# A change to a kernel

A Trainium2 kernel in raw Bass. Each change is traced through the code before it is run; then its result is given, and at the end why.

## The inputs

From the reference program:

~~~python
kernel_name = 'mk_gnn_resnorm_d4_gnn_r16_f038f3'
~~~

The reference program's inputs, by name, type and shape:

~~~text
x: float32 [6250, 32]
src: int32 [200000]
dst: int32 [200000]
edge_attr_32: float32 [200000, 32]
edge_weight: float32 [200000]
L1_gnn_lin0_w: float32 [32, 32]
L1_gnn_lin0_b: float32 [32]
L1_gnn_en1_w: float32 [128, 32]
L1_gnn_en1_b: float32 [128]
L1_gnn_en2_w: float32 [1024, 128]
L1_gnn_en2_b: float32 [1024]
L1_gnn_conv_bias: float32 [32]
L1_gnn_gru_wih: float32 [96, 32]
L1_gnn_gru_whh: float32 [96, 32]
L1_gnn_gru_bih: float32 [96]
L1_gnn_gru_bhh: float32 [96]
L2_gnn_weight: float32 [32, 32]
L2_gnn_bias: float32 [32]
~~~

## The kernel

This version passes the check below. Parts that the changes do not touch are left out, as marked.

~~~python
from contextlib import ExitStack, contextmanager
import concourse.bass as bass
from concourse import mybir
from concourse.alu_op_type import AluOpType as ALU
F32 = mybir.dt.float32
BF16 = mybir.dt.bfloat16
F16 = mybir.dt.float16
I32 = mybir.dt.int32
U32 = mybir.dt.uint32
ACT = mybir.ActivationFunctionType
AX = mybir.AxisListType.X
P = 128
NODES, D, EDGES, K = 6250, 32, 200000, 128
EQ, ET = 125, 1600
NQ, NM = 98, 64
WN = 8
NC = NM // WN
NB, PW = 4, 16
HI, LO = 49, 16
NW = HI * LO
TC, L, BODIES = 16, 4, 38
TP = L * TC * BODIES
TS = TC // 2
JC, JBODIES = 8, 49
JT = L * JC * JBODIES
RING = 64
AT = TS + 1
EC, BATCHES = 8, L * BODIES
OQ, OC = 128, 19
PAD = TP - (EDGES - 1) // P - NW
GATE = 4 * D
META = 5
ROW = META + D
STEPS0, STEPS1, ALPHA, EPS = 3, 6, 0.9, 1e-5
# ... lines 35 to 40 stand in the diff
@contextmanager
def phase(nc, *names):
    with ExitStack() as ctx:
        sems = [ctx.enter_context(nc.semaphore(n)) for n in names]
        with nc.Block() as block:
            yield (block, *sems)
        nc.gpsimd.dma_reset()
        for s in sems:
            nc.gpsimd.sem_clear(s)
        nc.all_engine_barrier()
class Chain:
    def __init__(self, eng, sem, base=0):
        self.eng, self.sem, self.base, self.n = eng, sem, base, 0
    def __call__(self, ins):
        self.n += 1
        ins.then_inc(self.sem, 1)
        self.eng.wait_ge(self.sem, self.base + self.n)
def peeled(eng, count, ahead=1, behind=0):
    yield from range(ahead)
    with eng.Fori(ahead, count - behind) as i:
        yield i
    yield from range(count - behind, count)
def is_first(i):
    return isinstance(i, int) and i == 0
def is_last(i, count):
    return isinstance(i, int) and i == count - 1
def wait_after_first(eng, sem, value):
    if not is_first(value):
        eng.wait_ge(sem, value)
def hold(eng, sem):
    eng.sem_inc(sem, 1)
class Mem:
    pass
def load_nodes(sp, dst, dram, sem):
    sp.dma_start(dst[0:FULL, :], dram[0:FULL * NM, :].rearrange("(q m) f -> q (m f)", m=NM)).then_inc(sem, 16)
    sp.dma_start(dst[FULL:FULL + 1, 0:REST * D],
                 dram[FULL * NM:NODES, :].rearrange("(q m) f -> q (m f)", q=1)).then_inc(sem, 16)
# ... lines 78 to 80 left out
        def _(sp):
            sp.dma_start(m.src[:, :], src.rearrange("(q t) -> q t", t=ET)).then_inc(edges_in, 16)
            sp.dma_start(m.dst[:, :], dst.rearrange("(q t) -> q t", t=ET)).then_inc(edges_in, 16)
            sp.dma_start(m.wcol[:, :], weight.rearrange("(q t) -> q t", t=ET)).then_inc(edges_in, 16)
            sp.wait_ge(edges_in, 48)
        @block.gpsimd
        def _(pool):
            nc.gpsimd.iota(m.iota_i[:, :], [[1, NW]], base=0, channel_multiplier=0).then_inc(iotas, 1)
            nc.gpsimd.iota(m.pcol_i[:, :], [[1, 1]], base=0, channel_multiplier=1).then_inc(iotas, 1)
# ... lines 90 to 170 left out
        def _(act):
            for k in range(8):
                act.wait_ge(turned, k + 1)
                nc.scalar.activation(m.rows_t[:, k, :], m.ps_g[0:RT, k % 4, 0:4 * EQ], ACT.Copy).then_inc(copied, 1)
# ... lines 175 to 251 left out
        attr_in, scattered, win_in = (attr_a, attr_b), (scat_a, scat_b), (win_a, win_b)
# ... lines 253 to 369 left out
        def _(act):
            with act.Fori(0, SBODIES) as i:
                for h in range(2):
                    act.wait_ge(added, i * 2 + h + 1)
                    nc.scalar.activation(m.start_sb[h], m.ps_start, ACT.Copy).then_inc(started, 1)
# ... lines 375 to 378 left out
        rows_in, (meta_kept, masked, degs, deg_sb), deg_out, held_sp = sems[0:4], sems[4:8], sems[8:12], sems[12]
# ... lines 380 to 433 left out
def close_up_sources(nc, m):
    with phase(nc, "numbers", "counted", "turned", "turned_sb", "placed", "summed", "moved", "reached", "totalled",
# ... lines 436 to 438 left out
        def _(sp):
            sp.wait_ge(rounded, 3)
            sp.dma_start(m.need_dram.unsqueeze(0), m.need_i[:, :]).then_inc(kept, 16)
            sp.wait_ge(kept, 16)
            sp.dma_start(m.need_at[:, :], m.need_dram.rearrange("(i k) -> i k", k=L)).then_inc(kept, 16)
            sp.wait_ge(kept, 32)
        @block.gpsimd
        def _(pool):
            nc.gpsimd.iota(m.rows_i[:, :], [[1, JT]], base=0, channel_multiplier=0).then_inc(numbers, 1)
# ... lines 448 to 473 left out
        def _(pe):
# ... lines 475 to 480 left out
            for ch in range(OC):
                mm = nc.tensor.matmul(m.ps_need, m.ones[:, :], m.reached[:, ch, :], start=(ch == 0), stop=(ch == OC - 1))
            mm.then_inc(totalled, 1)
            turn_chunk(0)
            for ch in range(OC):
# ... lines 486 to 489 left out
                for b in range(4):
                    mm = nc.tensor.matmul(m.ps_g[:, b, 0:JT // 4], m.src_turned[ch % 2],
# ... lines 492 to 495 left out
        def _(act):
            for ch in range(OC):
                act.wait_ge(turned, ch + 1)
                if ch >= 2:
                    act.wait_ge(summed, ch - 1)
                nc.scalar.activation(m.src_turned[ch % 2], m.ps_s2[ch % 2][0:OQ, 0:P], ACT.Copy).then_inc(turned_sb, 1)
def owner_of(own, c):
    return own.rearrange("t (q c) -> t c q", c=NC)[:, c, :]
def own_tiles(nc, m, dve, own, named, used):
    for ch in range(OC):
        if ch >= 2:
            dve.wait_ge(used, ch - 1)
        nc.vector.tensor_scalar(own[ch % 2], m.iota[0:OQ, :], m.win_of[:, ch:ch + 1], None, ALU.is_equal).then_inc(named, 1)
def node_degrees(nc, m):
    with phase(nc, "deg_in", "named", "summed", "copied", "rooted", "own") as (
            block, deg_in, named, summed, copied, rooted, own):
        @block.sync
        def _(sp):
            for j in range(3):
                sp.dma_start(m.deg_t[:, :, j * WN:(j + 1) * WN],
                             m.deg_dram[j, :].rearrange("(ch t n) -> t ch n", t=OQ, n=WN)).then_inc(deg_in, 16)
        @block.tensor
        def _(pe):
            pe.wait_ge(deg_in, 48)
            for ch in range(OC):
                pe.wait_ge(named, ch + 1)
                for c in range(NC):
                    mm = nc.tensor.matmul(m.ps_degree[:, c * 3 * WN:(c + 1) * 3 * WN], owner_of(m.own_e[ch % 2], c),
                                          m.deg_t[:, ch, :], start=(ch == 0 and c == 0), stop=(ch == OC - 1),
                                          skip_group_check=True)
                mm.then_inc(summed, 1)
        @block.vector
        def _(dve):
# ... lines 529 to 531 left out
            dve.wait_ge(summed, OC)
            psd = m.ps_degree.rearrange("q (c j n) -> q c j n", c=NC, j=3)
            per = lambda x: x.rearrange("q (c n) -> q c n", c=NC)
            do(V.tensor_copy(per(m.deg_w), psd[:, :, 0, :]))
            do(V.tensor_scalar(m.positive, m.deg_w, 0.0, 2.0 ** 15, ALU.is_gt, ALU.mult))
            do(V.tensor_scalar_max(m.deg_w, m.deg_w, 1e-38))
# ... lines 538 to 543 stand in the diff
                do(V.reciprocal(x, x))
            do(V.tensor_tensor(m.inv_w, m.deg_w, m.positive, ALU.mult))
        @block.scalar
        def _(act):
            act.wait_ge(copied, 1)
# ... lines 549 to 554 stand in the diff
    _, places = nc.values_load_multi_w_load_instructions(
        table, engines=[engine], min_val=0, max_val=(RING - 1) * D,
        skip_runtime_bounds_check_because="place_windows keeps every place within the ring and every block below JT // JC")
    return places
def gather_rows(nc, m, pool, got, landed, room, held):
    for b in range(JT // JC):
        if b >= RING // JC:
            pool.wait_ge(room, b - RING // JC + 1)
            hold(pool, held)
        elif b >= L:
            pool.wait_ge(landed, b - L + 1)
            hold(pool, held)
        for t in range(JC):
            row = b * JC + t
            nc.gpsimd.indirect_dma_start(
                m.xg_ring[:, row % RING * D:(row % RING + 1) * D], None, m.node_dram,
                bass.IndirectOffsetOnAxis(ap=m.src_c[:, row:row + 1], axis=0)).then_inc(got[b % L], 16)
def count_blocks(nc, m, sp, got, landed, copied, room):
    for i in peeled(sp, JBODIES):
        if not is_first(i):
            table = bass.at_runtime_partition(m.need_at[0:1, 0:L], i - 1)
            _, need = nc.values_load_multi_w_load_instructions(
                table, engines=[mybir.EngineType.SP], min_val=0, max_val=2 * L * BODIES - 1,
                skip_runtime_bounds_check_because="close_up_sources keeps every number between 0 and that of the last half batch")
        for j in range(L):
            sp.wait_ge(got[j], i * 16 * JC + 16 * JC)
            sp.sem_inc(landed, 1)
            if not is_first(i):
                sp.wait_ge(copied, (need[j] & 511) + 1)
                sp.sem_inc(room, 1)
def conv_pass(nc, m, after):
    U = TC // 2
    with phase(nc, "got_a", "got_b", "got_c", "got_d", "eh_a", "eh_b", "st_a", "st_b", "st_c", "st_d", "landed", "room",
               "copied", "masked", "twinned", "made", "summed", "g_done", "g_sb", "s_sb", "grouped", "pj_sb", "folded",
               "out_sb", "held_dve", "held_pool") as (block, *sems):
        got, eh_in, stored = sems[0:4], sems[4:6], sems[6:10]
        (landed, room, copied, masked, twinned, made, summed, g_done, g_sb, s_sb, grouped, pj_sb, folded, out_sb,
         held_dve, held_pool) = sems[10:26]
        def skewed(eng, *steps, tail=None, behind=0):
# ... lines 594 to 608 left out
        def _(pool):
            gather_rows(nc, m, pool, got, landed, room, held_pool)
        @block.sync
        def _(sp):
            count_blocks(nc, m, sp, got, landed, copied, room)
        @block.vector
        def _(dve):
            V = nc.vector
            dve.sem_inc(made, 2 * L)
            def meta(n, word):
                return m.meta_t[:, bass.ds(n * TC * 3, TC * 3)].rearrange("s (t r) -> s t r", r=3)[:, :, word]
            def prepare(i, n, h):
# ... lines 621 to 628 left out
                for q in range(2):
                    places = ring_rows(nc, m, mybir.EngineType.DVE, i, h, q)
# ... lines 631 to 709 left out
            def copy_sums(i, n, h):
                act.wait_ge(summed, n + 1 + L)
                act.wait_ge(folded, n + 1)
                for j in range(4):
                    rows = slice(D * j, D * (j + 1))
                    nc.scalar.activation(m.s_diag[h][rows, :, j, :],
                                         m.ps_s[rows, :, j, :], copy).then_inc(s_sb, 1)
# ... lines 717 to 744 left out
def plain_pass(nc, m, weight, after, encode=None):
    per = 2 if weight is not None else 1
    with phase(nc, "got_a", "got_b", "got_c", "got_d", "st_a", "st_b", "st_c", "st_d", "landed", "room", "copied", "masked",
               "summed", "s_sb", "folded", "out_sb", "held_act", "held_pool", "attr_a", "attr_b", "eh_a", "eh_b", "unpacked",
               "turned", "turned_sb", "encoded", "biased", "relu") as (block, *sems):
        got, stored, (landed, room, copied, masked, summed, s_sb, folded, out_sb, held_act, held_pool) = (
            sems[0:4], sems[4:8], sems[8:18])
        attr_in, eh_out, (unpacked, turned, turned_sb, encoded, biased, relu) = sems[18:20], sems[20:22], sems[22:28]
# ... lines 753 to 767 left out
        def _(pool):
            gather_rows(nc, m, pool, got, landed, room, held_pool)
        @block.sync
        def _(sp):
            count_blocks(nc, m, sp, got, landed, copied, room)
# ... lines 773 to 809 left out
        def _(dve):
# ... lines 811 to 813 left out
            def meta(n, word):
                return m.meta_t[:, bass.ds(n * TC * 3, TC * 3)].rearrange("s (t r) -> s t r", r=3)[:, :, word]
# ... lines 816 to 823 left out
            def copy_sums(i, n, h):
                dve.wait_ge(summed, n + 1 + L)
                dve.wait_ge(folded, n + 1)
                for j in range(4):
                    rows = slice(D * j, D * (j + 1))
                    V.tensor_copy(m.s_diag[h][rows, :, j, :],
                                  m.ps_s[rows, :, j, :]).then_inc(s_sb, 1)
            def copy_out(i, n, h):
                dve.wait_ge(folded, n + 1 + L)
                wait_after_first(dve, stored[h], i * 16)
                V.tensor_copy(m.part[h], m.ps_out).then_inc(out_sb, 1)
# ... lines 835 to 854 left out
            if encode is not None:
                dve.sem_inc(unpacked, 2)
                dve.sem_inc(turned_sb, 1)
                dve.sem_inc(biased, 2)
                dve.sem_inc(relu, 1)
# ... lines 860 to 863 left out
        def _(pe):
            mm = nc.tensor.matmul
            pe.sem_inc(summed, L)
            pe.sem_inc(folded, L)
            def sum_and_project(i, n, h):
                pe.wait_ge(copied, 2 * n + 2)
                pe.wait_ge(masked, n * per + per)
                pe.wait_ge(s_sb, n * 4 + 1)
# ... lines 872 to 874 left out
                s.then_inc(summed, 1)
                pe.wait_ge(s_sb, n * 4 + 5)
                pe.wait_ge(out_sb, n + 1)
                mm(m.ps_out, m.s[h], after, start=True, stop=True).then_inc(folded, 1)
            def turn_rows(i, n, h):
# ... lines 880 to 884 left out
                mt.then_inc(turned, 1)
# ... lines 886 to 889 left out
                    me = mm(m.ps_eh[h % 2][:, g, :], m.attr_t[h % 2][:, g * P:(g + 1) * P], m.en1[:, :], start=True, stop=True)
                me.then_inc(encoded, 1)
            if encode is not None:
                pe.sem_inc(turned, 2)
                pe.sem_inc(encoded, 2)
# ... lines 895 to 900 stand in the diff
        bounds = (0, 5, 10, 15, OC)
        @block.sync
        def _(sp):
            parts = m.part_dram.rearrange("(ch t n) o -> t ch (n o)", t=OQ, n=WN)
            for j in range(4):
                a, b = bounds[j], bounds[j + 1]
                sp.dma_start(m.parts[:, a:b, :], parts[:, a:b, :]).then_inc(parts_in[j], 16)
        @block.vector
        def _(dve):
            own_tiles(nc, m, dve, m.own_p, named, agg)
        @block.tensor
        def _(pe):
            for ch in range(OC):
# ... lines 914 to 916 left out
                for c in range(NC):
                    mm = nc.tensor.matmul(m.agg_of[c], owner_of(m.own_p[ch % 2], c), m.parts[:, ch, :],
                                          start=(ch == 0 and c % 2 == 0), stop=(ch == OC - 1),
                                          skip_group_check=True)
                mm.then_inc(agg, 1)
            pe.wait_ge(agg, OC)
def by_node(x, rows=NM):
    return x.unsqueeze(2).broadcast_to([NQ, rows, D])
def by_feature(x, rows=NM):
    return x[:, 0:D].unsqueeze(1).broadcast_to([NQ, rows, D])
def feats(x):
    return x.rearrange("q (m f) -> q m f", f=D)
def layer_norm(nc, m, do, to_act, from_act, x, y):
    V = nc.vector
# ... lines 931 to 948 left out
def load_everything(nc, m, x, w):
    with phase(nc, "cleared", "loaded") as (block, cleared, loaded):
        @block.vector
        def _(dve):
            do = Chain(dve, cleared)
            for t in (m.x, m.en1, m.lin0, m.gru_i, m.gru_h):
                do(nc.vector.memset(t, 0.0))
        @block.sync
        def _(sp):
# ... lines 958 to 963 left out
            def spread(x, rows, times):
# ... lines 965 to 974 left out
            for j in range(4):
                rows = slice(D * j, D * (j + 1))
# ... lines 977 to 986 left out
        def _(dve):
            do = Chain(dve, own)
            V = nc.vector
            do(V.tensor_tensor(m.gate_b[:, 0:2 * D], m.bias_i[:, 0:2 * D], m.bias_h[:, 0:2 * D], ALU.add))
            do(V.tensor_copy(m.gate_b[:, 2 * D:3 * D], m.bias_i[:, 2 * D:3 * D]))
            do(V.tensor_copy(m.gate_b[:, 3 * D:GATE], m.bias_h[:, 2 * D:3 * D]))
def propagate(nc, m):
    def scaled_state(src):
        with phase(nc, "ready", "stored", "own") as (block, ready, stored, own):
            @block.vector
            def _(dve):
                do = Chain(dve, own)
                do(nc.vector.tensor_tensor(feats(m.y), feats(src), by_node(m.inv_w), ALU.mult))
                dve.sem_inc(ready, 1)
            @block.sync
# ... lines 1002 to 1008 stand in the diff
            def _(dve):
                V = nc.vector
                do = Chain(dve, own)
                do(V.tensor_scalar_mul(m.y, m.x, 1.0 - ALPHA))
                for c in range(NB):
                    part = slice(c * PW * D, (c + 1) * PW * D)
# ... lines 1015 to 1018 left out
                do(V.tensor_tensor(feats(m.y), feats(m.h), by_node(m.inv_w), ALU.mult))
                dve.sem_inc(ready, 1)
            @block.sync
            def _(sp):
                store_nodes(sp, m, m.y, ready, stored)
# ... lines 1024 to 1030 stand in the diff
    with phase(nc, "to_act", "from_act", "own") as (block, to_act, from_act, own):
        @block.vector
        def _(dve):
            layer_norm(nc, m, Chain(dve, own), to_act, from_act, m.x, m.h)
        @block.scalar
        def _(act):
            root_for_norm(nc, m, act, to_act, from_act)
def turn(nc, m, pe, x, out_i, turned, turned_sb):
    for c in range(NB):
# ... lines 1040 to 1042 left out
        for j in range(4):
            mm = nc.tensor.transpose(m.ps_s2[s % 2][:, j * NQ:(j + 1) * NQ], x[:, (4 * c + j) * P:(4 * c + j + 1) * P],
                                     m.ident[0:NQ, 0:NQ])
        mm.then_inc(turned, 1)
def copy_turned(nc, m, act, out, out_i, turned, turned_sb):
    for c in range(NB):
        s = out_i * NB + c
        act.wait_ge(turned, s + 1)
        nc.scalar.activation(out[:, 4 * c:4 * c + 4, :], m.ps_s2[s % 2][:, 0:4 * NQ].rearrange("p (j q) -> p j q", q=NQ),
                             ACT.Copy).then_inc(turned_sb, 1)
def first_state(nc, m):
    with phase(nc, "turned", "turned_sb", "out_ps", "biased", "ready", "stored") as (
            block, turned, turned_sb, out_ps, biased, ready, stored):
        @block.tensor
        def _(pe):
            turn(nc, m, pe, m.x, 0, turned, turned_sb)
            pe.wait_ge(turned_sb, NB)
            for c in range(NB):
                for j in range(4):
                    mm = nc.tensor.matmul(m.agg[c][:, j * P:(j + 1) * P], m.turned_m[:, 4 * c + j, :], m.lin0,
                                          start=True, stop=True)
            mm.then_inc(out_ps, 1)
        @block.scalar
        def _(act):
            copy_turned(nc, m, act, m.turned_m, 0, turned, turned_sb)
            act.wait_ge(biased, NB)
            nc.scalar.activation(m.h, m.h, ACT.Relu).then_inc(ready, 1)
        @block.vector
        def _(dve):
            dve.wait_ge(out_ps, 1)
            for c in range(NB):
                nc.vector.tensor_tensor(feats(m.h[:, c * PW * D:(c + 1) * PW * D]), feats(m.agg[c]),
                                        by_feature(m.lin0_b, PW), ALU.add).then_inc(biased, 1)
        @block.sync
        def _(sp):
            store_nodes(sp, m, m.h, ready, stored)
def gru(nc, m):
    gates = m.gates.rearrange("q (m g) -> q m g", g=GATE)
    part = lambda j: gates[:, :, j * D:(j + 1) * D]
    with phase(nc, "biased", "relu", "turned", "turned_sb", "gate_ps", "gate_sb", "sig", "pre_n", "tanh",
# ... lines 1083 to 1085 left out
        def _(dve):
# ... lines 1087 to 1103 left out
            dve.sem_inc(ready, 1)
        @block.scalar
        def _(act):
# ... lines 1107 to 1115 left out
            nc.scalar.activation(part(2), part(2), ACT.Tanh).then_inc(tanh, 1)
# ... lines 1117 to 1129 left out
        def _(sp):
            store_nodes(sp, m, m.h, ready, stored)
def convolve(nc, m):
    first_state(nc, m)
    with nc.Fori(0, STEPS1):
        conv_pass(nc, m, m.en2_b)
# ... lines 1136 to 1154 stand in the diff
            V = nc.vector
            do = Chain(dve, own)
            for c in range(NB):
                do(V.tensor_tensor(feats(m.h[:, c * PW * D:(c + 1) * PW * D]), feats(m.agg[c]),
                                   by_node(m.inv_in[:, c * PW:(c + 1) * PW], PW), ALU.mult))
            do(V.tensor_tensor(feats(m.h), feats(m.h), by_feature(m.b2), ALU.add))
            do(V.tensor_scalar_max(m.h, m.h, 0.0))
# ... lines 1162 to 1178 stand in the diff
        @block.sync
        def _(sp):
            sp.dma_start(out[0:FULL * NM, :].rearrange("(q m) f -> q (m f)", m=NM),
                         m.x[0:FULL, :]).then_inc(stored, 16)
            sp.dma_start(out[FULL * NM:NODES, :].rearrange("(q m) f -> q (m f)", q=1),
                         m.x[FULL:FULL + 1, 0:REST * D]).then_inc(stored, 16)
            sp.wait_ge(stored, 32)
def build(nc, x, src, dst, attr, weight, w, out):
    m = Mem()
    with ExitStack() as whole:
        def make(stack):
            def sb(name, shape, dt=F32, halves=0):
                if halves:
                    return [stack.enter_context(nc.sbuf_tensor(f"sb_{name}{i}", shape, dt))[:] for i in range(halves)]
                return stack.enter_context(nc.sbuf_tensor(f"sb_{name}", shape, dt))[:]
            return sb
        sb = make(whole)
        dram = lambda name, shape, dt=F32: nc.dram_tensor(name, shape, dt, kind="Internal").ap()
        m.slots = dram("slots", [P * TP, ROW])
        m.eh_dram = dram("eh", [P, TP * K])
        m.node_dram = dram("node_rows", [NQ * NM, D])
        m.part_dram = dram("parts", [TP * WN, D])
        m.deg_dram = dram("degree_parts", [3, TP * WN])
        m.row_dram = dram("window_counts", [NW])
# ... lines 1203 to 1208 stand in the diff
        m.agg = [banks4[0:NQ, c, :] for c in range(NB)]
        m.agg_of = [banks4[0:NQ, c // 2, (c % 2) * WN * D:(c % 2 + 1) * WN * D] for c in range(NC)]
        m.ps_pair = [banks4[:, b, :].rearrange("k (t i n) -> k t i n", t=2, n=WN) for b in range(4)]
        m.ps_s = banks_s[:, 0, 0:TC * WN].rearrange("p (a j n) -> p a j n", j=4, n=WN)
        m.ps_out = banks_s[:, 1, 0:D]
# ... lines 1214 to 1217 left out
        m.ps_count = banks_s[0:HI, 0, 0:ST * LO]
        m.ps_src = banks_s[0:NQ, 1, 0:NM]
        m.ps_base = [banks4[0:EQ, b, 0:ST * LO] for b in range(2)]
        m.ps_start = banks4[0:HI, 2, 0:ST * LO]
        m.ps_turn = banks_p[:, 0, 0:EC * D]
# ... lines 1223 to 1228 stand in the diff
        m.ring_at, m.need_at = sb("ring_at", [BODIES, 2 * L * AT], I32), sb("need_at", [JBODIES, L], I32)
# ... lines 1230 to 1237 stand in the diff
            m.meta = sb("meta", [EQ, ET * META])
            m.pcol = sb("pcol", [P, 1])
            m.before = sb("before", [P, P])
            m.zero_b = sb("zero_b", [1, P], BF16)
            m.count, m.starts, m.total = sb("count", [HI, ST * LO]), sb("starts", [HI, ST * LO]), sb("total", [HI, LO])
# ... lines 1243 to 1264 left out
                m.win_row = sb("win_row", [EQ, ST * EQ], F16, halves=2)
# ... lines 1266 to 1268 left out
                m.ahead, m.win_now = sb("ahead", [EQ, ST], halves=2), sb("win_now", [EQ, ST], halves=2)
# ... lines 1270 to 1272 left out
                m.rows = sb("rows", [EQ, ST, ROW], halves=2)
# ... lines 1274 to 1279 left out
        sb = make(whole)
        m.src_c, m.meta_t = sb("src_c", [P, JT], U32), sb("meta_t", [P, TP * 3])
        m.mask = sb("mask", [P, TC, WN], halves=L)
        eh = sb("eh_sb", [P, 2, TC * K])
        m.eh = [eh[:, h] for h in range(2)]
        m.en1, m.en1_b = sb("en1", [P, 4 * K]), sb("en1_b", [P, 4 * K])
        m.x, m.h, m.y = (sb(n, [NQ, NM * D]) for n in ("x_sb", "h_sb", "y_sb"))
        m.en2, m.en2_b, m.w2 = sb("en2", [K, D, D]), sb("en2_b", [P, D]), sb("w2", [P, D])
# ... lines 1288 to 1292 left out
        with ExitStack() as encode:
            sb = make(encode)
            m.src_t = sb("src_t", [P, TP])
            m.rows_i, m.rows_f = sb("rows_i", [P, JT], I32), sb("rows_f", [P, JT])
            m.ones, m.reached = sb("ones", [OQ, 1]), sb("reached", [OQ, OC, JT // JC])
            m.need_f, m.need_i = sb("need_f", [1, JT // JC]), sb("need_i", [1, JT // JC], I32)
            m.into, m.src_turned = sb("into", [OQ, JT], halves=2), sb("src_turned", [OQ, P], halves=2)
            m.rowin = sb("rowin", [P, TC * ROW], halves=L)
# ... lines 1301 to 1313 stand in the diff
        m.s_diag = sb("s", [P, TC // 4, 4, WN], halves=L)
# ... lines 1315 to 1321 stand in the diff
        spare = spread[:, 0:32 * NQ].rearrange("p (a g q) -> p a g q", a=2, q=NQ)
        m.turned_m, m.turned_h = spare[:, 0], spare[:, 1]
        with phase(nc, "own") as (block, own):
            @block.vector
            def _(dve):
                do = Chain(dve, own)
                for x in m.s:
                    do(nc.vector.memset(x, 0.0))
# ... lines 1330 to 1334 left out
def kernel(x, src, dst, edge_attr_32, edge_weight, L1_gnn_lin0_w, L1_gnn_lin0_b, L1_gnn_en1_w, L1_gnn_en1_b,
# ... lines 1336 to 1342 left out
    def put(name, a):
        arrays[name] = np.ascontiguousarray(a)
        return nc.dram_tensor(name, arrays[name].shape, mybir.dt.from_np(arrays[name].dtype), kind="ExternalInput").ap()
# ... lines 1346 to 1359 left out
~~~

## The check

Each version is built for the chip and then run in the instruction-level simulator with its race detector on. The run must end, and the outputs must be finite and agree with the reference within bounds. A version can fail by a data race, a semaphore race, a deadlock, NaN or inf, wrong values, a read of memory that it has not written, or a refusal by the build. The simulator fills memory that was never written with NaN and refuses most reads of bytes that still belong to an earlier tile.

## Change 1, to the kernel above

~~~diff
--- before.py
+++ after.py
@@ -35,6 +35,10 @@
 ST, SBODIES = 16, 50
 HT, HBODIES = 40, 20
 RT = ET // 16
+BLOCKS = NQ * NM // P
+CODES, CELLS = BLOCKS * WN, BLOCKS * P
+SLOTS, THIRDS, HOTS = NW // LO, 3, 4
+CB, CHUNKS = 7, 14
 FULL = NODES // NM
 REST = NODES - FULL * NM
 assert EQ * ET == EDGES and TP >= EDGES // P + NW and JT * P >= EDGES and JT % 4 == 0 and OQ * OC == TP and NW == NQ * NC and 2 * EC == TC and NB * PW == NM
@@ -538,6 +542,8 @@
             do(V.tensor_scalar_add(per(m.inv_self), psd[:, :, 1, :], 1.0))
             do(V.tensor_scalar_max(per(m.inv_in), psd[:, :, 2, :], 1.0))
             do(V.tensor_scalar_max(m.inv_out, m.deg_out[:, :], 1.0))
+            do(V.tensor_copy(per(m.own_edges), psd[:, :, 2, :]))
+            do(V.tensor_tensor(per(m.own_edges), per(m.own_edges), psd[:, :, 1, :], ALU.subtract))
             dve.sem_inc(copied, 1)
             dve.wait_ge(rooted, 4)
             for x in (m.deg_w, m.inv_self, m.inv_in, m.inv_out):
@@ -549,6 +555,65 @@
             nc.scalar.activation(m.deg_w, m.deg_w, ACT.Sqrt, scale=2.0 ** 30).then_inc(rooted, 1)
             for x in (m.inv_self, m.inv_in, m.inv_out):
                 nc.scalar.activation(x, x, ACT.Sqrt).then_inc(rooted, 1)
+def name_cells(nc, m):
+    T = L * TC
+    with phase(nc, "filled", "win_out", "win_in", "placed", "coded") as (block, filled, win_out, win_in, placed, coded):
+        @block.sync
+        def _(sp):
+            sp.wait_ge(filled, 2)
+            sp.dma_start(m.win_dram.rearrange("(a b) -> a b", a=TC), m.filling[:, :]).then_inc(win_out, 16)
+            sp.wait_ge(win_out, 16)
+            sp.dma_start(m.win_dram[2 * TC:2 * TC + TP].rearrange("(ch t) -> t ch", t=OQ), m.win_of[:, :],
+                         allow_slow_non_contiguous=True).then_inc(win_out, 16)
+            sp.wait_ge(win_out, 32)
+            sp.dma_start(m.all_win[0:BODIES, 0:T],
+                         m.win_dram[2 * TC:2 * TC + TP].rearrange("(i e) -> i e", e=T)).then_inc(win_in, 16)
+            ends = m.win_dram.rearrange("(b e) -> b e", e=TC)[:, TC - 1:TC]
+            for k in range(2):
+                sp.dma_start(m.all_win[:, T + k * L:T + k * L + L],
+                             ends[1 - k:1 - k + BATCHES + L, :].rearrange("(i g) e -> i (g e)", g=L),
+                             allow_slow_non_contiguous=True).then_inc(win_in, 16)
+            sp.wait_ge(win_in, 48)
+        @block.vector
+        def _(dve):
+            V = nc.vector
+            V.memset(m.filling[:, :], float(NW - 1)).then_inc(filled, 1)
+            V.memset(m.all_win[:, :], float(NW - 1)).then_inc(filled, 1)
+            meta = m.meta_t.rearrange("s (t r) -> s t r", r=3)
+            code = m.meta_t.bitcast(F16).rearrange("s (t r) -> s t r", r=6)
+            step = Chain(dve, coded)
+            step(V.tensor_copy(m.cell_i[:, :], m.src_t[:, :]))
+            step(V.tensor_scalar(m.cell_j[:, :], m.cell_i[:, :], 7, 3, ALU.logical_shift_right, ALU.logical_shift_left))
+            step(V.tensor_copy(m.cell[:, :], m.cell_j[:, :]))
+            step(V.tensor_tensor(m.cell[:, :], m.cell[:, :], meta[:, :, 0], ALU.add))
+            step(V.tensor_tensor(m.cell[:, :], m.cell[:, :], meta[:, :, 2], ALU.mult))
+            step(V.tensor_scalar_add(code[:, :, 4], m.cell[:, :], -1.0))
+            step(V.tensor_scalar(m.cell_j[:, :], m.cell_i[:, :], P - 1, None, ALU.bitwise_and))
+            step(V.tensor_copy(code[:, :, 5], m.cell_j[:, :]))
+            step(V.tensor_copy(m.codes[:, :], m.iota[:, 0:CODES]))
+            do = Chain(dve, placed)
+            dve.wait_ge(win_in, 48)
+            do(V.tensor_scalar_min(m.all_win[:, :], m.all_win[:, :], float(NW - 1)))
+            do(V.tensor_copy(m.all_i[:, :], m.all_win[:, :]))
+            do(V.tensor_scalar(m.all_slot[:, :], m.all_i[:, :], 4, 0xffff, ALU.logical_shift_right, ALU.bitwise_and))
+            do(V.tensor_copy(m.slot[:, :], m.all_slot[:, :]))
+            do(V.tensor_scalar(m.all_i[:, :], m.all_i[:, :], LO - 1, 3, ALU.bitwise_and, ALU.logical_shift_left))
+            do(V.tensor_copy(m.all_win[:, :], m.all_i[:, :]))
+            done = m.slot[:, T:T + L]
+            flush = m.flush_f.rearrange("i (g k) -> i g k", k=3)
+            do(V.tensor_tensor(flush[:, :, 2], m.slot[:, T + L:T + 2 * L], done, ALU.is_gt))
+            do(V.tensor_scalar_add(done, done, 1.0))
+            do(V.tensor_scalar_mul(flush[:, :, 1], done, float(P)))
+            do(V.tensor_scalar_mul(m.third[:, :], m.slot[:, :], 43.0))
+            do(V.tensor_copy(m.all_i[:, :], m.third[:, :]))
+            do(V.tensor_scalar(m.all_i[:, :], m.all_i[:, :], 7, 0xffff, ALU.logical_shift_right, ALU.bitwise_and))
+            do(V.tensor_copy(m.third[:, :], m.all_i[:, :]))
+            do(V.scalar_tensor_tensor(m.third[:, :], m.third[:, :], -float(THIRDS), m.slot[:, :], ALU.mult, ALU.add))
+            do(V.tensor_scalar_mul(m.third[:, :], m.third[:, :], float(CELLS)))
+            do(V.tensor_copy(flush[:, :, 0], m.third[:, T:T + L]))
+            do(V.tensor_copy(m.flush_at[:, :], m.flush_f[:, :]))
+            do(V.tensor_tensor(m.third[:, 0:T], m.third[:, 0:T], m.all_win[:, 0:T], ALU.add))
+            do(V.tensor_copy(m.place_at[:, :], m.third[0:BODIES, 0:T]))
 def ring_rows(nc, m, engine, i, h, q):
     first = (2 * h + q) * AT
     table = bass.at_runtime_partition(m.ring_at[0:1, first:first + AT], i)
@@ -895,6 +960,221 @@
                 skewed(pe, (turn_rows, 0), (encode_rows, 1), (sum_and_project, 0))
             else:
                 skewed(pe, (sum_and_project, 0))
+def adjacency_pass(nc, m):
+    with phase(nc, "win_in", "kept", "cleared") as (block, win_in, kept, cleared):
+        @block.sync
+        def _(sp):
+            sp.dma_start(m.win_row, m.win_dram[2 * TC:2 * TC + TP].unsqueeze(0).broadcast_to([P, TP])).then_inc(win_in, 16)
+            sp.wait_ge(win_in, 16)
+        @block.vector
+        def _(dve):
+            V = nc.vector
+            V.memset(m.keep[:, 0:1], 0.0).then_inc(kept, 1)
+            dve.wait_ge(win_in, 16)
+            V.tensor_tensor(m.keep[:, 1:TP], m.win_row[:, 1:TP], m.win_row[:, 0:TP - 1], ALU.is_equal).then_inc(kept, 1)
+            dve.wait_ge(kept, 2)
+            V.memset(m.cells, 0.0).then_inc(cleared, 1)
+            dve.wait_ge(cleared, 1)
+    with phase(nc, "got_a", "got_b", "got_c", "got_d", "st_a", "st_b", "st_c", "st_d", "landed", "room", "copied", "masked",
+               "summed", "s_sb", "folded", "out_sb", "held_act", "held_pool", "coded", "hot", "tabled", "added", "flushed_a", "flushed_b") as (
+            block, *sems):
+        got, stored = sems[0:4], sems[4:8]
+        (landed, room, copied, masked, summed, s_sb, folded, out_sb, held_act, held_pool, coded, hot, tabled, added,
+         *flushed) = sems[8:24]
+        def skewed(eng, *steps):
+            for i in peeled(eng, BODIES, ahead=2):
+                for h in range(L):
+                    for f, lag in steps:
+                        if h >= lag:
+                            f(i, i * L + h - lag, h - lag)
+                        elif not is_first(i):
+                            f(i - 1, i * L + h - lag, h - lag + L)
+            for late in range(max(lag for _, lag in steps)):
+                for f, lag in steps:
+                    if lag > late:
+                        h = L + late - lag
+                        f(BODIES - 1, (BODIES - 1) * L + h, h)
+        @block.gpsimd
+        def _(pool):
+            gather_rows(nc, m, pool, got, landed, room, held_pool)
+        @block.sync
+        def _(sp):
+            count_blocks(nc, m, sp, got, landed, copied, room)
+        @block.scalar
+        def _(act):
+            def flush(i, b, h):
+                table = bass.at_runtime_partition(m.flush_at[0:1, 3 * h:3 * h + 3], i)
+                _, (third, row, done) = nc.values_load_multi_w_load_instructions(
+                    table, engines=[mybir.EngineType.Activation], min_val=0, max_val=SLOTS * P,
+                    skip_runtime_bounds_check_because="name_cells keeps the third below THIRDS * CELLS and the row below (SLOTS + 1) * P")
+                act.wait_ge(added, b * TC)
+                act.dma_start(m.cells_dram[bass.ds(row, P), :], m.cells[:, bass.ds(third, CELLS)],
+                              cond=done).then_inc(flushed[h % 2], 16)
+            def copy_rows(i, n, h):
+                for q in range(2):
+                    places = ring_rows(nc, m, mybir.EngineType.Activation, i, h, q)
+                    if q == 0:
+                        act.wait_ge(summed, n + 1)
+                        hold(act, held_act)
+                    act.wait_ge(landed, (places[TS] & 255) + 1)
+                    hold(act, held_act)
+                    for t in range(TS):
+                        c = nc.scalar.activation(m.xs[h][:, (q * TS + t) * D:(q * TS + t + 1) * D],
+                                                 m.xg_ring[:, bass.ds(places[t], D)], ACT.Copy)
+                    c.then_inc(copied, 1)
+            def copy_sums(i, n, h):
+                act.wait_ge(summed, n + 1 + L)
+                act.wait_ge(folded, n + 1)
+                for j in range(4):
+                    rows = slice(D * j, D * (j + 1))
+                    nc.scalar.activation(m.s_diag[h][rows, :, j, :],
+                                         m.ps_s[rows, :, j, :], ACT.Copy).then_inc(s_sb, 1)
+            def copy_out(i, n, h):
+                act.wait_ge(folded, n + 1 + L)
+                wait_after_first(act, stored[h], i * 16)
+                nc.scalar.activation(m.part[h], m.ps_out, ACT.Copy).then_inc(out_sb, 1)
+                act.wait_ge(out_sb, n + 2)
+                act.dma_start(m.part_dram[bass.ds(n * TC * WN, TC * WN), :], m.part[h]).then_inc(stored[h], 16)
+            def copy_and_flush(i, n, h):
+                copy_rows(i, n, h)
+                if not (is_first(i) and h == 0):
+                    flush(i, n, h)
+            skewed(act, (copy_and_flush, 0), (copy_sums, 1), (copy_out, 2))
+            flush(BODIES, BATCHES, 0)
+            act.wait_ge(flushed[1], 8 * BATCHES)
+            act.dma_start(m.cells_dram[0:P, :], m.cells[:, 0:CELLS]).then_inc(flushed[1], 16)
+            act.wait_ge(flushed[0], 8 * BATCHES)
+            act.wait_ge(flushed[1], 8 * BATCHES + 16)
+            for h in range(L):
+                act.wait_ge(stored[h], BODIES * 16)
+        @block.vector
+        def _(dve):
+            V = nc.vector
+            def meta(n, word):
+                return m.meta_t[:, bass.ds(n * TC * 3, TC * 3)].rearrange("s (t r) -> s t r", r=3)[:, :, word]
+            def cells_from(place):
+                return m.cells[:, bass.ds(place, CELLS)].rearrange("p (s x) -> p s x", x=P)[:, :, 0:WN]
+            def masks(i, n, h):
+                dve.wait_ge(summed, n + 1)
+                V.tensor_tensor(m.mask[h], meta(n, 0).unsqueeze(2).broadcast_to([P, TC, WN]),
+                                m.node1[:, :].unsqueeze(1).broadcast_to([P, TC, WN]), ALU.is_equal).then_inc(masked, 1)
+                dve.wait_ge(masked, n * 2 + 1)
+                V.tensor_tensor(m.mask[h], m.mask[h], meta(n, 1).unsqueeze(2).broadcast_to([P, TC, WN]),
+                                ALU.mult).then_inc(masked, 1)
+            def add_cells(i, n, h):
+                table = bass.at_runtime_partition(m.place_at[0:1, h * TC:(h + 1) * TC], i)
+                _, places = nc.values_load_multi_w_load_instructions(
+                    table, engines=[mybir.EngineType.DVE], min_val=0, max_val=(THIRDS - 1) * CELLS + (LO - 1) * WN,
+                    skip_runtime_bounds_check_because="name_cells keeps every place within the thirds")
+                codes = m.meta_t.bitcast(F16)[:, bass.ds(n * TC * 6, TC * 6)].rearrange("s (t r) -> s t r", r=6)
+                V.tensor_copy(m.code[h % 2].rearrange("s (t k) -> s t k", k=2), codes[:, :, 4:6]).then_inc(coded, 1)
+                dve.wait_ge(coded, n + 1)
+                def name(t):
+                    if t >= HOTS:
+                        dve.wait_ge(tabled, n * TC + t - HOTS + 1)
+                    V.tensor_scalar(m.hot_row[t % HOTS], m.codes[:, 0:P], m.code[h % 2][:, 2 * t + 1:2 * t + 2], None,
+                                    ALU.is_equal).then_inc(hot, 1)
+                    V.tensor_scalar(m.hot_code[t % HOTS], m.codes[:, :], m.code[h % 2][:, 2 * t:2 * t + 1], None,
+                                    ALU.is_equal).then_inc(hot, 1)
+                def add(t):
+                    dve.wait_ge(tabled, n * TC + t + 1)
+                    if not (is_first(i) and h == 0 and t == 0):
+                        dve.wait_ge(added, n * TC + t)
+                    here = cells_from(places[t])
+                    V.scalar_tensor_tensor(here, here, m.keep[:, bass.ds(n * TC + t, 1)], m.ps_cells[t % HOTS],
+                                           ALU.mult, ALU.add).then_inc(added, 1)
+                ahead = HOTS - 1
+                for t in range(ahead):
+                    name(t)
+                if not (is_first(i) and h < 2):
+                    dve.wait_ge(flushed[1 - h % 2], 8 * n - 8 * (h % 2))
+                for t in range(TC):
+                    if t + ahead < TC:
+                        name(t + ahead)
+                    add(t)
+            skewed(dve, (masks, 0), (add_cells, 0))
+        @block.tensor
+        def _(pe):
+            mm = nc.tensor.matmul
+            pe.sem_inc(summed, L)
+            pe.sem_inc(folded, L)
+            def sum_rows(i, n, h):
+                pe.wait_ge(copied, 2 * n + 2)
+                pe.wait_ge(masked, n * 2 + 2)
+                if not (is_first(i) and h == 0):
+                    pe.wait_ge(s_sb, n * 4)
+                for a in range(TC // 4):
+                    s = mm(m.ps_s[:, a, :, :], m.xs[h][:, a * P:(a + 1) * P], m.mask[h][:, 4 * a:4 * a + 4, :],
+                           start=True, stop=True)
+                s.then_inc(summed, 1)
+            def project(i, n, h):
+                pe.wait_ge(s_sb, n * 4 + 4)
+                if not (is_first(i) and h == 0):
+                    pe.wait_ge(out_sb, n)
+                mm(m.ps_out, m.s[h], m.fold, start=True, stop=True).then_inc(folded, 1)
+            def table_cells(i, n, h):
+                for t in range(TC):
+                    pe.wait_ge(hot, n * 2 * TC + 2 * t + 2)
+                    if not (is_first(i) and h == 0 and t < HOTS):
+                        pe.wait_ge(added, n * TC + t - HOTS + 1)
+                    mm(m.ps_cells[t % HOTS], m.hot_row[t % HOTS], m.hot_code[t % HOTS], start=True,
+                       stop=True).then_inc(tabled, 1)
+            skewed(pe, (table_cells, 0), (sum_rows, 0), (project, 1))
+def dense_pass(nc, m, own_dram, after):
+    with phase(nc, "rows_in", "ch_a", "ch_b", "used", "named", "done", "kept") as (
+            block, rows_in, ch_a, ch_b, used, named, done, kept):
+        chunk_in = (ch_a, ch_b)
+        per = BLOCKS // CB
+        def by_slot(eng):
+            for i in peeled(eng, SLOTS // 2):
+                for h in range(2):
+                    yield i, i * 2 + h, h
+            yield SLOTS // 2, SLOTS - 1, 0
+        @block.sync
+        def _(sp):
+            for x, dram in ((m.x_rows, m.node_dram), (m.own_rows, own_dram)):
+                sp.dma_start(x.rearrange("p (s f) -> p s f", f=D), dram.rearrange("(s p) f -> p s f", p=P)).then_inc(rows_in, 16)
+            for i, n, h in by_slot(sp):
+                if not is_first(i):
+                    sp.wait_ge(used, n - 1)
+                for k in range(per):
+                    sp.dma_start(m.chunk[h * per + k], m.cells_dram[bass.ds(n * P, P), k * CB * P:(k + 1) * CB * P]
+                                 ).then_inc(chunk_in[h], 16)
+            sp.wait_ge(rows_in, 32)
+        @block.vector
+        def _(dve):
+            dve.wait_ge(rows_in, 32)
+            for i, n, h in by_slot(dve):
+                if not is_first(i):
+                    dve.wait_ge(used, n - 1)
+                nc.vector.tensor_copy(m.own_now[h], m.own_rows[:, bass.ds(n * D, D)]).then_inc(named, 1)
+        @block.tensor
+        def _(pe):
+            mm = nc.tensor.matmul
+            pe.wait_ge(rows_in, 32)
+            for i, n, h in by_slot(pe):
+                if not is_first(i):
+                    pe.wait_ge(kept, n - 1)
+                for k in range(per):
+                    pe.wait_ge(chunk_in[h], i * 16 * per + (k + 1) * 16)
+                    for c in range(CB):
+                        b = k * CB + c
+                        j = b % 4
+                        mm(m.ps_dense[h][D * j:D * (j + 1), :], m.x_rows[:, b * D:(b + 1) * D],
+                           m.chunk[h * per + k][:, c * P:(c + 1) * P], start=(b < 4), stop=(j != 1 and b >= BLOCKS - 4))
+                pe.wait_ge(named, n + 1)
+                mm(m.ps_dense[h][D:2 * D, :], m.own_now[h], m.ident[:, :], start=False, stop=True).then_inc(used, 1)
+            pe.wait_ge(kept, SLOTS)
+            by_column = m.turned.rearrange("p (q m) -> p m q", m=NM)
+            for c in range(NM):
+                last = mm(m.agg[c // PW][:, c % PW * D:(c % PW + 1) * D], by_column[:, c, :], after, start=True, stop=True)
+            last.then_inc(done, 1)
+            pe.wait_ge(done, 1)
+        @block.scalar
+        def _(act):
+            for i, n, h in by_slot(act):
+                act.wait_ge(used, n + 1)
+                nc.scalar.activation(m.turned[:, bass.ds(n * P, P)], m.ps_dense[h], ACT.Copy).then_inc(kept, 1)
 def add_tiles(nc, m):
     with phase(nc, "parts_a", "parts_b", "parts_c", "parts_d", "named", "agg") as (block, *sems):
         parts_in, named, agg = sems[0:4], sems[4], sems[5]
@@ -1002,7 +1282,10 @@
             def _(sp):
                 store_nodes(sp, m, m.y, ready, stored)
     def step(encode):
-        plain_pass(nc, m, 1, m.fold, encode)
+        if encode is not None:
+            plain_pass(nc, m, 1, m.fold, encode)
+        else:
+            adjacency_pass(nc, m)
         add_tiles(nc, m)
         with phase(nc, "ready", "stored", "own") as (block, ready, stored, own):
             @block.vector
@@ -1024,7 +1307,7 @@
     scaled_state(m.x)
     step(0)
     step(1)
-    with nc.Fori(2, STEPS0):
+    for _ in range(2, STEPS0):
         step(None)
     norm_phase(nc, m)
 def norm_phase(nc, m):
@@ -1136,19 +1419,27 @@
         add_tiles(nc, m)
         gru(nc, m)
     norm_phase(nc, m)
-def scale_and_store(nc, m, by):
-    with phase(nc, "ready", "stored", "own") as (block, ready, stored, own):
-        @block.vector
-        def _(dve):
-            Chain(dve, own)(nc.vector.tensor_tensor(feats(m.y), feats(m.x), by_node(by), ALU.mult))
+def scale_and_store(nc, m, by, own_edges=None):
+    with phase(nc, "ready", "stored", "own_ready", "own_stored", "own") as (
+            block, ready, stored, own_ready, own_stored, own):
+        @block.vector
+        def _(dve):
+            do = Chain(dve, own)
+            do(nc.vector.tensor_tensor(feats(m.y), feats(m.x), by_node(by), ALU.mult))
             dve.sem_inc(ready, 1)
+            if own_edges is not None:
+                do(nc.vector.tensor_tensor(feats(m.h), feats(m.y), by_node(own_edges), ALU.mult))
+                dve.sem_inc(own_ready, 1)
         @block.sync
         def _(sp):
             store_nodes(sp, m, m.y, ready, stored)
+            if own_edges is not None:
+                sp.wait_ge(own_ready, 1)
+                sp.dma_start(m.own_dram.rearrange("(q m) f -> q (m f)", m=NM), m.h).then_inc(own_stored, 16)
+                sp.wait_ge(own_stored, 16)
 def graph_conv(nc, m):
-    scale_and_store(nc, m, m.inv_out)
-    plain_pass(nc, m, None, m.w2)
-    add_tiles(nc, m)
+    scale_and_store(nc, m, m.inv_out, m.own_edges)
+    dense_pass(nc, m, m.own_dram, m.w2)
     with phase(nc, "own") as (block, own):
         @block.vector
         def _(dve):
@@ -1162,17 +1453,15 @@
     norm_phase(nc, m)
 def self_loop_conv(nc, m):
     scale_and_store(nc, m, m.inv_self)
-    plain_pass(nc, m, 2, m.fold)
-    add_tiles(nc, m)
+    dense_pass(nc, m, m.node_dram, m.fold)
     with phase(nc, "own") as (block, own):
         @block.vector
         def _(dve):
             V = nc.vector
             do = Chain(dve, own)
             for c in range(NB):
-                part = slice(c * PW * D, (c + 1) * PW * D)
-                do(V.tensor_tensor(m.h[:, part], m.agg[c], m.y[:, part], ALU.add))
-            do(V.tensor_tensor(feats(m.h), feats(m.h), by_node(m.inv_self), ALU.mult))
+                do(V.tensor_tensor(feats(m.h[:, c * PW * D:(c + 1) * PW * D]), feats(m.agg[c]),
+                                   by_node(m.inv_self[:, c * PW:(c + 1) * PW], PW), ALU.mult))
     norm_phase(nc, m)
 def store_result(nc, m, out):
     with phase(nc, "stored") as (block, stored):
@@ -1203,6 +1492,9 @@
         m.win_rows, m.whi_rows = dram("window_rows", [ET * EQ], F16), dram("window_digits", [ET * EQ], F16)
         m.ring_of_dram, m.block_of_dram = (dram(n, [TP], I32) for n in ("ring_places", "row_blocks"))
         m.need_dram = dram("tiles_needed", [JT // JC], I32)
+        m.win_dram = dram("tile_windows", [TC * (BATCHES + 2 * L)])
+        m.cells_dram = dram("adjacency", [(SLOTS + 1) * P, CELLS])
+        m.own_dram = dram("own_rows", [NQ * NM, D])
         psum = lambda name, n: whole.enter_context(nc.psum_tensor(name, [P, n, 512], F32))[:]
         banks4, banks_s, banks_p = psum("banks4", 4), psum("banks_s", 2), psum("banks_p", 2)
         m.ps_g = banks4
@@ -1223,6 +1515,8 @@
         m.ps_deg = [banks4[0:3, b, 0:TC * WN] for b in range(2)]
         m.ps_eh = [banks4[:, 2 * b:2 * b + 2, :] for b in range(2)]
         m.ps_need = banks_p[0:1, 0, 0:JT // JC]
+        m.ps_cells = [banks4[:, b, 0:CODES].rearrange("p (s x) -> p s x", x=WN) for b in range(HOTS)]
+        m.ps_dense = [banks_s[:, h, 0:P] for h in range(2)]
         m.ps_degree = banks4[0:NQ, 1, 0:NC * 3 * WN]
         m.iota, m.win_of = sb("iota", [P, NW]), sb("win_of", [OQ, OC])
         m.row_of = sb("row_of", [OQ, OC])
@@ -1230,8 +1524,10 @@
         m.ident = sb("ident", [P, P])
         m.node1, m.fold = sb("node1", [P, WN]), sb("fold", [P, D])
         m.deg_out = sb("deg_out", [NQ, NM])
-        m.deg_w, m.positive, m.inv_w, m.inv_self, m.inv_in, m.inv_out, m.stat = (
-            sb(n, [NQ, NM]) for n in ("deg_w", "positive", "inv_w", "inv_self", "inv_in", "inv_out", "stat"))
+        m.deg_w, m.positive, m.inv_w, m.inv_self, m.inv_in, m.inv_out, m.own_edges, m.stat = (
+            sb(n, [NQ, NM]) for n in ("deg_w", "positive", "inv_w", "inv_self", "inv_in", "inv_out", "own_edges", "stat"))
+        m.place_at, m.flush_at = sb("place_at", [BODIES, L * TC], I32), sb("flush_at", [BODIES + 1, 3 * L], I32)
+        m.codes = sb("codes", [P, CODES], F16)
         with ExitStack() as setup:
             sb = make(setup)
             m.win, m.whi, m.wlo, m.shi, m.slo = (sb(n, [EQ, ET]) for n in ("win", "whi", "wlo", "shi", "slo"))
@@ -1301,13 +1597,30 @@
             m.deg_s = sb("deg_s", [3, TC * WN], halves=L)
             m.deg_t = sb("deg_t", [OQ, OC, 3 * WN])
             m.own_e = sb("own_e", [OQ, NW], halves=2)
+            m.cell_i, m.cell_j, m.cell = sb("cell_i", [P, TP], I32), sb("cell_j", [P, TP], I32), sb("cell", [P, TP])
+            m.filling = sb("filling", [TC, BATCHES + 2 * L])
+            m.all_win, m.slot, m.third = (sb(n, [BODIES + 1, L * TC + 2 * L]) for n in ("all_win", "slot", "third"))
+            m.all_i, m.all_slot = (sb(n, [BODIES + 1, L * TC + 2 * L], I32) for n in ("all_i", "all_slot"))
+            m.flush_f = sb("flush_f", [BODIES + 1, 3 * L])
             unpack_rows(nc, m)
             close_up_sources(nc, m)
             node_degrees(nc, m)
+            name_cells(nc, m)
         sb = make(whole)
         m.xg_ring = sb("xg", [P, RING * D])
         m.xs = sb("xs", [P, TC * D], halves=L)
-        spread, g = sb("spread", [P, 2, TS, D, WN]), sb("g", [P, 2, D, 2 * TC, WN])
+        ns, ng = 2 * TS * D * WN, 2 * D * 2 * TC * WN
+        work = sb("work", [P, ns + ng])
+        spread = work[:, 0:ns].rearrange("p (h t i n) -> p h t i n", h=2, i=D, n=WN)
+        g = work[:, ns:ns + ng].rearrange("p (h i t n) -> p h i t n", h=2, i=D, n=WN)
+        m.cells, m.win_row = work[:, 0:THIRDS * CELLS + P], work[:, 0:TP]
+        m.keep = eh.rearrange("p h x -> p (h x)")[:, 0:TP]
+        m.hot_row, m.hot_code = sb("hot_row", [P, P], BF16, halves=HOTS), sb("hot_code", [P, CODES], BF16, halves=HOTS)
+        m.code = sb("code", [P, 2 * TC], halves=2)
+        m.chunk = [work[:, c * CB * P:(c + 1) * CB * P] for c in range(CHUNKS)]
+        m.turned = work[:, CHUNKS * CB * P:CHUNKS * CB * P + CELLS]
+        m.x_rows, m.own_rows = (eh[:, h, 0:BLOCKS * D] for h in range(2))
+        m.own_now = sb("own_now", [P, D], halves=2)
         m.spread, m.g = [spread[:, h] for h in range(2)], [g[:, h] for h in range(2)]
         m.parts = g[0:OQ, 0].rearrange("p i t n -> p (i t n)")[:, 0:OC * WN * D].rearrange("p (ch x) -> p ch x", ch=OC)
         m.gates = g[0:NQ, 1].rearrange("p i t n -> p (i t n)")
@@ -1315,7 +1628,7 @@
         m.s = [x.rearrange("p a j n -> p (a j n)") for x in m.s_diag]
         m.part = sb("part", [P, D], halves=L)
         m.pj = sb("pj", [P, 2 * P], halves=2)
-        spread = spread.rearrange("p h t i n -> p (h t i n)")
+        spread = work[:, 0:ns]
         m.attr, m.attr_t = ([spread[:, h * EC * D:(h + 1) * EC * D] for h in pair] for pair in ((0, 1), (2, 3)))
         m.row_buf = [spread[:, 4 * EC * D + h * EC * ROW:4 * EC * D + (h + 1) * EC * ROW] for h in range(2)]
         m.own_p = [spread[0:OQ, h * NW:(h + 1) * NW] for h in range(2)]
~~~

### Trace

1. Hunks in order.
- Constants: BLOCKS = 98*64/128 = 49, CODES = 392, CELLS = 6272, SLOTS = 49, THIRDS = 3, HOTS = 4, CB = 7, CHUNKS = 14.
- `node_degrees`: writes `m.own_edges`.
- `name_cells`: new phase. It writes `win_dram`, `all_win`, `place_at`, `flush_at` and `codes`, and overwrites word 2 of `meta_t`.
- `adjacency_pass`: new, with 24 semaphores in its second phase. It uses the four banks of banks4 through `ps_cells`, both banks of banks_s, `cells`, `keep`, `hot_*`, `code` and `cells_dram`.
- `dense_pass`: new, with `chunk`, `turned`, `ps_dense`, `x_rows`, `own_rows` and `own_now`.
- `propagate`: the last step calls `adjacency_pass`, in a Python loop.
- `scale_and_store`, `graph_conv`, `self_loop_conv`: moved to the dense form, with `own_dram`.
- `build`: new DRAM, views and tiles; `work` replaces `spread` and `g`.

2. Sizes. `work` has ns = 2*8*32*8 = 4096 plus ng = 2*32*32*8 = 16384, so 20480 elements. `m.cells` needs 3*6272+128 = 18944. Chunks take 14*7*128 = 12544 and `turned` ends at 18816. `keep` takes 2432 of eh's 4096, and `x_rows` 1568 of 2048. All of these views fit. The total SBUF sum cannot be formed from the printed lines; the lasting growth is several KiB per partition.

3. `name_cells`, DRAM side. `win_dram` has 16*160 = 2560 words. `filling` [16,160] is written, `win_out` 16 is waited for, then words 32..2463 are written, then 32 is waited for. `ends[1:157]` and `ends[0:156]` give 39 rows of 4. Row i, column g of k=0 holds the last window of batch n-1, and k=1 that of batch n-2. The three loads fill disjoint parts of `all_win`, and 48 is their full count. Ordered.

4. Is the flush condition backwards? It is `slot(n-2) > slot(n-1)`, true only if windows descend. The start is filled with NW-1, and the final store goes to `cells_dram[0:P, :]`, which is slot 0, so the design is consistently descending. The lines that fill `win_of` are left out. Division by three: 49*43 = 2107, >>7 = 16; 47*43 = 2021, >>7 = 15; 2*43 = 86 gives 0. Correct. The largest place is 12544+120, and its last touched column is 12544+120+6144+7 = 18815. Inside.

5. Codes: (src>>7)*8 + word 0, times word 2, minus 1. With word 0 counted from one (`node1` suggests this; its fill is left out), this gives 0..391, or -1 for a dropped edge; F16 holds these exactly. Word 2 is read before half 4 is written, and `step` chains each instruction. The former user of word 2, `plain_pass(nc, m, 2, ...)`, is removed.

6. Flush claims `max_val=SLOTS*P` = 6272, yet the third reaches 12544. The real address 12544+6272 = 18816 lies inside `cells`, and the runtime check is skipped, so the printed lines show no fault.

7. Table pipeline. PE writes bank t%4 after `added` >= n*16+t-3, so tile t-4 has been read. `name(t)` reuses hot slot t%4 after `tabled` >= n*16+t-3; for t<4 of the next batch, the previous `add(15)` already waited for `tabled` = n*16. `add` waits for `added` n*16+t, which orders consecutive read-modify-writes, as the Trainium skill demands for VectorE (the drain does not make a same-engine read-after-write safe). PSUM banks stay apart.

8. Flush semaphores. Flush b goes to `flushed[b % 2]`, starting at b=1. For n=2 DVE waits `flushed[1]` >= 16, flush 1. For n=3 it waits `flushed[0]` >= 16, flush 2. For n=151 it waits `flushed[0]` >= 1200, which is flushes 2..150, 75*16. The end waits for 1216 on each: 76 flushes each. Flush n+1 waits for `added` (n+1)*16, and batch n began only after flush n-1, so no two flushes in flight share a count. Closed.

9. The small sums chain, by hand. PE starts with `summed` 4 and `folded` 4. At n=0, ACT `copy_rows` waits for `summed` >= 1, copies, and `copied` reaches 2. DVE masks raise `masked` to 2. PE `sum_rows` 0 needs no `s_sb` and raises `summed` to 5. ACT `copy_sums` 0 waits for `summed` >= 5 and `folded` >= 1, and `s_sb` reaches 4. PE `project` 0 waits for `s_sb` >= 4, skips `out_sb` for the first, and `folded` reaches 5. ACT `copy_out` 0, in the slot h=2, waits for `folded` >= 5 and then copies with `.then_inc(out_sb, 1)`, making `out_sb` = 1.

10. The next line is `act.wait_ge(out_sb, n + 2)`, at n=0 a wait for 2. Is there an extra increment of 1 somewhere? In `plain_pass` the PE's waits are `s_sb, n * 4 + 1` and `out_sb, n + 1`, which imply a starting credit there. In `adjacency_pass` PE waits for `out_sb, n` and skips the first, so this pass runs without credit. The scalar block contains no `sem_inc` apart from `hold(act, held_act)`; the vector block has none; PE increments only `summed`, `folded` and `tabled`; `gather_rows` and `count_blocks` never receive `out_sb` (their holds use `held_pool`, `landed` and `room`). The whole function is in the diff, with nothing left out.

11. Could a later `copy_out` raise it? That one is on the same ACT stream, behind the blocked wait. `phase` clears semaphores at its end, so no old count helps. The count stays 1. ACT stops in body 0 after its batch 2 row copy, its flush and `copy_sums` of batch 1. Then PE's sums and `project` 2 lack `s_sb`, DVE runs out of released masks or of flushes, and SP and Pool stall with them. The block never ends.

12. `dense_pass`, briefly. Slot n waits for `used` n-1 before reloading half h, so slot n-2 is finished. Chunk waits are 7*16 per slot, on a semaphore per half. `kept` n-1 protects `ps_dense`. `named` n+1 covers `own_now`. In `scale_and_store`, `ready` follows the chained multiply, and `own_ready` does likewise.

13. Weighing. The table and flush counts agree; the missing credit for `wait_ge(out_sb, n + 2)` is certain on every schedule and is met at the first output of `adjacency_pass`, before `dense_pass` runs. A build refusal over space or the claimed register bound remains a small possibility. The forecast is that ACT hangs waiting for `out_sb` 2 with the value at 1.

Verdict before the run: it deadlocks (chance of passing: 3 in 100).

### Result

The version deadlocked.

~~~text
DeadlockException: Deadlock detected!
simulate(): machine quiescent with 7 timeline(s) still parked — deadlock:
  Core 0: ACT waits for an instruction of its own.
  The program has branches, so an instruction said to be still to come may never run.
  Core 0: ACT is stuck at I-24574 (DMACopy, kernel.py:1037): out_sb (Sem112) is 1 and must be >= 2. ACT I-24740 (Activation, kernel.py:1035) would add 1, but comes 52 instructions after this wait, on the same engine; 10 more instructions would add to it.
  Core 0: PE is stuck at I-29335 (EventSemaphore, just before kernel.py:1107): copied (Sem106) is 6 and must be >= 8. ACT I-24641 (Activation, kernel.py:1022) would add 1, but comes 21 instructions after I-24574, where ACT is stuck; 17 more instructions would add to it.
  Core 0: DVE is stuck at I-27067 (TensorScalarPtr, kernel.py:1075): flushed_b (Sem127) is 16 and must be >= 32. ACT I-24732 (DMACopy, kernel.py:1011) would add 16, but comes 46 instructions after I-24574, where ACT is stuck; 5 more instructions would add to it.
  Core 0: PL is stuck at I-19152 (EventSemaphore, just before kernel.py:634): room (Sem107) is 0 and must be >= 1. SP I-24082 (EventSemaphore) would add 1, but SP is stuck at it; 3 more instructions would add to it.
  Core 0: SP is stuck at I-24082 (EventSemaphore): copied (Sem106) is 6 and must be >= 13. ACT I-24641 (Activation, kernel.py:1022) would add 1, but comes 21 instructions after I-24574, where ACT is stuck; 17 more instructions would add to it.
~~~

## Trying a fix

Step 10 found it: ACT waits on itself, `out_sb` 1 of 2, in `adjacency_pass`. PE waits for `n`, so the wait needs `n + 1`; a credit would unguard `ps_out`. `dense_pass` has another miscount: partial waits on `chunk_in[h]` while seven loads share it; only the full count proves landing.

~~~diff
--- before.py
+++ after.py
@@ -1034,5 +1034,5 @@
                 wait_after_first(act, stored[h], i * 16)
                 nc.scalar.activation(m.part[h], m.ps_out, ACT.Copy).then_inc(out_sb, 1)
-                act.wait_ge(out_sb, n + 2)
+                act.wait_ge(out_sb, n + 1)
                 act.dma_start(m.part_dram[bass.ds(n * TC * WN, TC * WN), :], m.part[h]).then_inc(stored[h], 16)
             def copy_and_flush(i, n, h):
@@ -1156,6 +1156,6 @@
                 if not is_first(i):
                     pe.wait_ge(kept, n - 1)
+                pe.wait_ge(chunk_in[h], i * 16 * per + 16 * per)
                 for k in range(per):
-                    pe.wait_ge(chunk_in[h], i * 16 * per + (k + 1) * 16)
                     for c in range(CB):
                         b = k * CB + c
~~~

Output n raises `out_sb` to n + 1, so ACT's store follows its copy and PE's next projection still waits for that copy. The full `chunk_in` count is reached by the seven loads of one half, and the next seven wait for `used`. No space is added. The deadlock ended the run before `dense_pass`, so values, the conditional flush or another race there may still fail; a pass is more likely than not. Chance of passing: 72 in 100.

The patched version passed the check.

The run confirms the build, the order and the values of the patched version in the simulator; it was not run on a chip. The `out_sb` line cures the deadlock and gives up nothing. The `chunk_in` hunk follows from the count rule but no run tested it alone. It gives up the overlap of a slot's first matmuls with that slot's later loads; the other half's loads can still overlap.

## Why change 1 failed

A wait must be met by increments issued before it on its own engine, or by another engine. That comes from the code and the message. Before the change the last step ran `plain_pass`, whose PE waits for `out_sb` at `n + 1`, likely on a starting credit; the new pass has none, and its PE waits for `n`. A chip would hang too, since no other engine adds to `out_sb` and ACT does not pass its own wait.

The trace in hindsight. The forecast was right. Step 10 decided it, with step 9's count.

Step 11 names the wrong wait for PE in "PE's sums and `project` 2 lack `s_sb`": PE stands in `sum_rows` 3 on `copied`, 6 against 8. `s_sb` would be short too, 8 against 12, but that wait comes after the one on `copied`, and `project` 2 comes later still. Its "released masks or of flushes" is settled as flushes: 16 against 32.

Step 12 is false in treating "Chunk waits are 7*16 per slot" as settling the loads. PE waits at `i * 16 * per + (k + 1) * 16` while seven DMAs may be in flight on one semaphore. The Trainium skill's page "DMA: Bandwidth & Descriptors" says later DMAs' increments can fill such a count; only k=6, at 112 for i=0, is the full sum. The patched version waits for that sum before the first chunk is read. The deadlock came first, so the partial waits were never reached by a run.

Steps 4 and 5 rested partly on left-out lines.

To carry over. When a new pass is modelled on one that may start its semaphores with credits, recount each wait from zero, above all a wait placed right after its own increment on the same engine. Also check partial waits on a semaphore that several DMAs in flight share.
